# A change to a kernel

A Trainium2 kernel in raw Bass. Each change is traced through the code before it is run; then its result is given, and at the end why.

## The inputs

The reference program's inputs, by name, type and shape:

~~~text
x: float32 [64, 64, 1024]
itok_B_8_3872: int32 [64]
itok_B_0_7: int32 [64]
itok_B_0_2: int32 [64]
condB_codebook: float32 [64]
L0_cond_log_dt: float32 [64]
L0_cond_C: float32 [64, 64, 2]
L0_cond_log_A_real: float32 [64, 64]
L0_cond_A_imag: float32 [64, 64]
L0_cond_D: float32 [64]
L1_cond_W: float32 [1024, 1024]
L1_cond_Wr: float32 [8, 1024]
L1_cond_A: float32 [8, 16, 1024]
L1_cond_B: float32 [8, 1024, 16]
L2_cond_W: float32 [1024, 1024]
L2_cond_lora_A: float32 [5, 1024, 32]
L2_cond_lora_B_w: float32 [1024, 32]
L3_cond_weight: float32 [1024, 1024]
L3_cond_scale_log: float32 [1024, 8, 1]
L3_cond_lora_A: float32 [64, 1024]
L3_cond_lora_B: float32 [1024, 64]
~~~

## The kernel

This version passes the check below. Parts that the changes do not touch are left out, as marked.

~~~python
from contextlib import ExitStack
import math
import concourse.bass as bass
from concourse import mybir
F32 = mybir.dt.float32
F32R = mybir.dt.float32r
I32 = mybir.dt.int32
U32 = mybir.dt.uint32
ALU = mybir.AluOpType
ACT = mybir.ActivationFunctionType
AX_X = mybir.AxisListType.X
P = 128
BANK = 512
MAGIC = 12582912.0
LN2_HI, LN2_LO = 0.693145751953125, 1.42860682030941723e-6
TWO_PI = (6.28125, 0.0019350051879882812, 3.0199157663446e-07)
BIG = 3.0e38
def resid_stack_kernel(nc, x, lengths, languages, labels, codebook, log_dt, C_ri, log_A_real, A_imag, D_skip,
                       W1, Wr, A_lang, B_lang, W2, A_lab, B_lab, W3, scale_log, A3_lora, B3_lora, out):
    B, H, L = x.shape
    N = A_imag.shape[1]
    NC = L // P
    E, R, _ = A_lang.shape
    ER = E * R
    NL, _, RL = A_lab.shape
    LR = NL * RL
    R3 = A3_lora.shape[0]
    K_CODES = codebook.shape[0]
    HB = 2
    TILES = H // HB
    SPAN = 32
    LOWC = ER + E + LR
    C_H, C_LOG, C_LOW = L, L + ER, L + ER + E
    MW = L + LOWC
    EW = L + ER
    KP = 2 * P
    PARTS = P // SPAN
    MULT = SPAN + 2 * PARTS + 2
    assert (B, N, ER, LR, HB * B, L // SPAN) == (64, 64, 128, 160, P, SPAN)
    MT = EW // P
    kpad = nc.dram_tensor("kpad", [H, 2, KP], F32, kind="Internal").ap()
    cursor = [(nc.sbuf_base + 31) // 32 * 32]
    def place(name, shape, dt, at=None):
        off = cursor[0] if at is None else at
        size = 4 * math.prod(shape[1:])
        t = nc.alloc_sbuf_tensor_at(name, shape, dt, offset=off)
        cursor[0] = off + (size + 31) // 32 * 32
        return t
    QUARTERS = 4
    QO = L // QUARTERS
    QT_TILES = QO // P
    QCOLS = QT_TILES * L
    ident = place("ident", [P, P], F32)
    iota = place("iota", [P, K_CODES], F32)
# ... lines 55 to 65 left out
    region_carry = cursor[0]
# ... lines 67 to 73 left out
    cursor[0] = after_lowrank
    Bw3 = place("Bw3", [P, NC, 3 * RL], F32)
    A3 = [place("A3a", [P, NC, QO], F32)]
    region_q = cursor[0]
# ... lines 78 to 82 left out
    cb = place("cb", [P, K_CODES], F32)
# ... lines 84 to 89 left out
    scale3 = place("scale3", [P, NC, NC], F32)
    inv_scale3 = place("inv_scale3", [P, NC, NC], F32)
    assert cursor[0] <= nc.sbuf_usable_end, cursor[0]
    E1 = place("E1", [P, NC, EW], F32, at=region_m)
    A2 = place("A2", [P, NC, L], F32)
# ... lines 95 to 97 left out
    A3hh = place("A3hh", [2 * R3, L], F32R)
    A3lo = place("A3lo", [2 * R3, L], F32R)
    assert cursor[0] <= region_carry, (cursor[0], region_carry)
# ... lines 101 to 107 stand in the diff
    C_U, C_W, C_CHUNK = slice(SPAN, SPAN + PARTS), slice(SPAN + PARTS, SPAN + 2 * PARTS), SPAN + 2 * PARTS
    theta = place("theta", [P, H, MULT], F32, at=region_q)
    turns = place("turns", [P, H, MULT], F32)
# ... lines 111 to 117 left out
    Kh = place("Kh", [H, P], F32R)
    Kl = place("Kl", [H, P], F32R)
    assert cursor[0] <= region_q + 4 * (5 * QCOLS + 2 * 1024)
# ... lines 121 to 133 stand in the diff
    len_i = place("len_i", [P, B], I32)
    len_f = place("len_f", [P, B], F32)
    ids_i = place("ids_i", [P, 2], I32)
# ... lines 137 to 141 left out
    codesT = place("codesT", [K_CODES, 3, P], F32)
    sel = place("sel", [K_CODES, K_CODES], F32)
    assert cursor[0] <= region_carry + 4 * NC * EW
    CB = NC * B
    SB = CB - B
# ... lines 147 to 150 left out
    QB = place("QB", [P, HB, PARTS, SPAN], F32, at=at_quant3)
# ... lines 152 to 167 left out
    SL_ROWS = NC // HB
# ... lines 169 to 178 left out
    assert cursor[0] <= region_lowrank + 4 * NC * QO, (cursor[0], region_lowrank)
    with ExitStack() as ctx:
        bank = [ctx.enter_context(nc.psum_tensor(f"bank{n}", [P, BANK], F32)) for n in range(8)]
# ... lines 182 to 188 stand in the diff
            sem("consts_ready"), sem("pool_step"), sem("bw_ready"), sem("e1_ready"), sem("a2_ready"))
        dve_step, act_step, stage_full, stage_free = sem("dve_step"), sem("act_step"), sem("stage_full"), sem("stage_free")
        places_ready, sel_ready, early_done = sem("places_ready"), sem("sel_ready"), sem("early_done")
        nat_rem, nat_sin, nat4_ready = sem("nat_rem"), sem("nat_sin"), sem("nat4_ready")
        tab_rem, tab_sin, tab_pow, tab_out = sem("tab_rem"), sem("tab_sin"), sem("tab_pow"), sem("tab_out")
        exp_ready, exp_done, cols_ready, a3_pad = sem("exp_ready"), sem("exp_done"), sem("cols_ready"), sem("a3_pad")
        kern_full, kern_taken, kernT_full = sem("kern_full"), sem("kern_taken"), sem("kernT_full")
        kf_ready, kh_ready, kl_ready = sem("kf_ready"), sem("kh_ready"), sem("kl_ready")
        b3_hi, b3_lo = sem("b3_hi"), sem("b3_lo")
        quant_init, quant_done, v_used = sem("quant_init"), sem("quant_done"), sem("v_used")
        qt_full, qt_free, a3_ready = sem("qt_full"), sem("qt_free"), sem("a3_ready")
        m_full, m_taken, m_lo, lowrank_hi, lowrank_lo = sem("m_full"), sem("m_taken"), sem("m_lo"), sem("lowrank_hi"), sem("lowrank_lo")
        passed = {e: sem(f"waits_passed_{e}") for e in ("dve", "pool")}
        def hold(eng, name):
# ... lines 203 to 221 stand in the diff
        M_LAST = mno["m", LAST_Q, 0]
        def m_bank(n):
            return bank[2 + n % 6 if n < M_LAST else 4 + n % 4]
        def m_before(n):
            return max([k + 1 for k in range(n) if m_bank(k) is m_bank(n)], default=0)
        def stage(j):
            return bank[jobno[j] % 2]
        def m_parts(q, mt):
            cols = slice(q * QO, (q + 1) * QO)
# ... lines 231 to 265 left out
        with nc.Block() as block:
            @block.sync
            def _(sp):
# ... lines 269 to 272 left out
                def load_q(i):
                    sp.wait_ge(xq_done, HB * i)
                    load_x(i, X, x_loaded)
                def load_T(i):
                    sp.wait_ge(xT_done, HB * i)
                    load_x(i, XT, xt_loaded)
# ... lines 279 to 311 stand in the diff
                sp.wait_ge(consts_ready, 1)
                sp.dma_start(kpad[:, :, 0:P], zpad[:, :, :]).then_inc(kpad_stored, 16)
                sp.dma_start(Drow[:, :], D_skip.rearrange("(a h) -> a h", a=1)).then_inc(ld_d, 16)
                for it in range(NC):
                    sp.dma_start(LA[:, it, :, :], A_lab[:, it * P:(it + 1) * P, :].rearrange("l i r -> i l r")).then_inc(ld_la, 16)
# ... lines 317 to 354 left out
            def _(pool):
# ... lines 356 to 386 left out
                def step(ins):
                    n_step[0] += 1
                    ins.then_inc(pool_step, 1)
                    pool.wait_ge(pool_step, n_step[0])
# ... lines 391 to 400 left out
                pool.wait_ge(consts_ready, 1)
                def finish_quarter(q):
                    for t in range(QT_TILES):
                        pool.wait_ge(v_used, QT_TILES * q + t + 1)
# ... lines 405 to 430 stand in the diff
                    if j == ("lap", MT - 1):
                        pool.wait_ge(lowrank_hi, 3)
                        pool.tensor_tensor(Ml[:, :, C_H:C_LOW], AT[:, :, :], Mh[:, :, C_H:C_LOW].bitcast(F32), ALU.subtract).then_inc(lowrank_lo, 1)
                        pool.tensor_tensor(Ml[:, :, C_LOW:MW], LAp[:, 0:NC, :], Mh[:, :, C_LOW:MW].bitcast(F32), ALU.subtract).then_inc(lowrank_lo, 1)
# ... lines 435 to 441 left out
                    elif name == "m":
                        q, mt = which
                        n = mno[j]
                        pool.wait_ge(m_taken, n + 1)
                        rows, hi, lo = m_parts(q, mt)
                        if mt == MT:
                            rows = slice(2 * RL, 3 * RL)
                            lo = hi = hi[2 * RL:3 * RL, :]
                            pool.wait_ge(m_lo, n)
                            pool.wait_ge(a3_ready, QT_TILES * min(q + 2, QUARTERS))
# ... lines 452 to 458 stand in the diff
                            expand_b(0, first=True)
                            pool.wait_ge(qb_step, Q_STEPS)
                        elif j == ("m", LAST_Q, 4):
                            pool.wait_ge(tab_out, 1)
# ... lines 463 to 481 left out
            def _(pe):
# ... lines 483 to 576 left out
                def several(j, count, one):
                    if jobno[j] >= 2:
                        pe.wait_ge(stage_free, jobno[j] - 1)
                    for n in range(count):
                        last = one(stage(j), n)
# ... lines 582 to 590 stand in the diff
                        pe.wait_ge(b3_lo, 2)
                        pe.wait_ge(a3_pad, 1)
                    o = (q * QT_TILES + t) * P
                    cols = slice(half * BANK, (half + 1) * BANK)
                    factors = ((B3s[:, o:o + P], A3hh[:, cols]), (B3s[:, o:o + P], A3lo[:, cols]))
                    several(("delta", q, n), 2, lambda ps, m: pe.matmul(ps[:, :], *factors[m], start=(m == 0), stop=(m == 1)))
                def w2t(ot, half):
# ... lines 598 to 601 left out
                def codes_t():
                    pe.wait_ge(places_ready, 1)
                    src = (cbw[:, 3, :], tau[:, 0:K_CODES], cb[:, :])
                    several(("codesT",), 3, lambda ps, n: pe.transpose(ps[0:K_CODES, n * P:(n + 1) * P], src[n], ident[:, :]))
                def codes():
# ... lines 607 to 609 left out
                def nat4_t():
                    pe.wait_ge(nat4_ready, 1)
                    several(("nat4",), 4, lambda ps, n: pe.transpose(ps[:, n * H:(n + 1) * H], nat4[:, n, :], ident[0:H, 0:H]))
                def at(g):
                    if g == 0:
                        pe.wait_ge(ld_rank, 48)
                    several(("at", g), 4, lambda ps, n: pe.transpose(
# ... lines 617 to 632 stand in the diff
                                             start=(it == 0), stop=(it == NC - 1))
                    last.then_inc(qt_full, 1)
                def lap(mt):
# ... lines 636 to 640 left out
                def a3(q, n):
# ... lines 642 to 645 left out
                def kern():
# ... lines 647 to 649 left out
                    for h in range(H):
                        last = pe.matmul(bank[2][0:SPAN, PARTS * h:PARTS * (h + 1)], Vt[:, h, :], X1T[:, h, 0:PARTS], start=True, stop=True)
                    last.then_inc(kern_full, 1)
                def kern_transpose():
                    pe.wait_ge(kf_ready, 1)
                    for k in range(PARTS):
                        last = pe.transpose(bank[3][0:H, k * SPAN:(k + 1) * SPAN], Kt[:, k, :], ident[0:SPAN, 0:SPAN])
                    last.then_inc(kernT_full, 1)
                def m(q, mt):
# ... lines 659 to 666 left out
                        pe.wait_ge(m_taken, m_before(n))
                    rows = 3 * RL if mt == MT else P
                    for kt in range(NC):
# ... lines 670 to 676 stand in the diff
                    do[name](*which)
                    if j == ("m", LAST_Q, 4):
                        state_transpose(0, first=True)
# ... lines 680 to 703 left out
            def _(act):
# ... lines 705 to 785 left out
                def step(ins):
                    n_step[0] += 1
                    ins.then_inc(act_step, 1)
                    act.wait_ge(act_step, n_step[0])
                def take(j, out, in_, scale=1.0):
                    act.wait_ge(stage_full, jobno[j] + 1)
                    act.activation(out, in_, ACT.Copy, scale=scale).then_inc(stage_free, 1)
                def sines(k):
                    act.wait_ge(tab_rem, k + 1)
                    rows = slice(k * HH, (k + 1) * HH)
# ... lines 796 to 802 left out
                def state_columns():
# ... lines 804 to 808 left out
                    for hh, rows in enumerate((lo_n, hi_n)):
                        for n, (t, scale) in enumerate(((pow_r, 1.0), (pow_i, 1.0), (pow_i, -1.0))):
                            last = act.activation(coef[rows, :, :, n], t[rows, hh:H:HB, C_CHUNK:MULT], ACT.Copy, scale=scale)
                    last.then_inc(cols_ready, 1)
                def kernel_rows():
# ... lines 814 to 819 stand in the diff
                    step(act.activation(nat[:, 4, :], nat[:, 3, :], ACT.Sin, scale=0.5))
                    step(act.activation(nat[:, 5, :], nat[:, 3, :], ACT.Abs))
                    act.activation(nat[:, 6, :], nat[:, 5, :], ACT.Sin, bias=half_pi[0:H, 0:1], scale=-0.5).then_inc(nat_sin, 1)
                def init_quarter(q):
                    act.activation(qq[q][:, :, :].rearrange("p t k -> p (t k)"), cb[:, 0:1].to_broadcast([P, QCOLS]), ACT.Copy).then_inc(quant_init, 1)
# ... lines 825 to 853 stand in the diff
                    elif name == "wrt":
                        take(j, AT[:, :, ER:ER + E], stage(j)[:, 0:NC * E].rearrange("p (c e) -> p c e", c=NC))
                    elif name == "qt":
                        kt = which[0]
# ... lines 858 to 861 left out
                        s = 2 + 3 * (kt % 2)
                        act.wait_ge(qt_full, kt + 1)
# ... lines 864 to 871 stand in the diff
                        if mt == MT - 1:
                            act.wait_ge(stage_free, jobno[j] + 1)
                            act.activation(Mh[:, :, C_H:C_LOW], AT[:, :, :], ACT.Copy).then_inc(lowrank_hi, 1)
                            act.activation(Mh[:, :, C_LOW:MW], LAp[:, 0:NC, :], ACT.Copy).then_inc(lowrank_hi, 1)
# ... lines 876 to 881 left out
                    else:
                        q, mt = which
                        n = mno[j]
                        rows, hi, _ = m_parts(q, mt)
                        act.wait_ge(m_full, n + 1)
                        act.activation(hi, m_bank(n)[rows, 0:QO], ACT.Copy)
                        if n == 0:
                            act.wait_ge(lowrank_lo, 3)
# ... lines 890 to 898 stand in the diff
                        elif j == ("m", LAST_Q, 3):
                            for hh in range(HB):
# ... lines 901 to 932 left out
            def _(dve):
# ... lines 934 to 958 left out
                LEVELS = ((0, ODD, BEFORE_ODD), (1, slice(3, 4), slice(1, 2)), (1, slice(5, 6), slice(3, 4)), (0, EVEN, BEFORE_EVEN))
# ... lines 960 to 992 left out
                    def step(ins):
                        done[0] += 1
                        ins.then_inc(gate_step, 1)
                        dve.wait_ge(gate_step, GATE_STEPS * i + done[0])
# ... lines 997 to 1074 left out
                def step(ins):
                    n_step[0] += 1
                    ins.then_inc(dve_step, 1)
                    dve.wait_ge(dve_step, n_step[0])
                def exp_to(dst, src, rows, w):
                    t = [ex[0:rows, n, 0:w] for n in range(6)]
                    bits = ex_bits[0:rows, 0:w]
                    step(dve.tensor_scalar(t[0], src, -87.0, 88.0, ALU.max, ALU.min))
                    step(dve.tensor_scalar(t[1], t[0], 1.0 / math.log(2.0), MAGIC, ALU.mult, ALU.add))
                    step(dve.tensor_scalar(t[2], t[1], MAGIC, None, ALU.subtract))
                    step(dve.scalar_tensor_tensor(t[3], t[2], -LN2_HI, t[0], ALU.mult, ALU.add))
                    step(dve.scalar_tensor_tensor(t[4], t[2], -LN2_LO, t[3], ALU.mult, ALU.add))
                    step(dve.tensor_scalar(t[5], t[4], 1.0 / math.factorial(7), None, ALU.mult))
                    for n in range(6, 0, -1):
                        step(dve.scalar_tensor_tensor(t[5], t[5], 1.0 / math.factorial(n), t[4], ALU.add, ALU.mult))
                    step(dve.tensor_scalar(t[5], t[5], 1.0, None, ALU.add))
                    step(dve.tensor_scalar(bits, t[2], 127.0, float(1 << 23), ALU.add, ALU.mult))
                    step(dve.tensor_tensor(dst, t[5], bits.bitcast(F32), ALU.mult))
                def reduce_angle(dst, ang, tmp):
                    step(dve.tensor_scalar(tmp, ang, 1.0 / (2 * math.pi), MAGIC, ALU.mult, ALU.add))
                    step(dve.tensor_scalar(tmp, tmp, MAGIC, None, ALU.subtract))
                    step(dve.scalar_tensor_tensor(dst, tmp, -TWO_PI[0], ang, ALU.mult, ALU.add))
                    step(dve.scalar_tensor_tensor(dst, tmp, -TWO_PI[1], dst, ALU.mult, ALU.add))
                    return dve.scalar_tensor_tensor(dst, tmp, -TWO_PI[2], dst, ALU.mult, ALU.add)
# ... lines 1099 to 1127 left out
                for n, (lo_part, raw, hi_part) in enumerate(((B3s[R3:2 * R3, :], B3raw[R3:2 * R3, :], B3s[R3:2 * R3, :]),
                                                             (A3lo[0:R3, :], A3raw[0:R3, :], A3hh[0:R3, :]))):
                    dve.wait_ge(b3_hi, n + 1)
                    dve.tensor_tensor(lo_part, raw, hi_part.bitcast(F32), ALU.subtract).then_inc(b3_lo, 1)
# ... lines 1132 to 1191 stand in the diff
                step(dve.tensor_copy(held[:, 0:1], cb[:, 0:1]))
                step(dve.tensor_copy(held[:, 1:K_CODES], kept_code[:, 0:K_CODES - 1]))
                step(dve.tensor_tensor(kept_code, kept_code, held, ALU.subtract))
                rise = kept_code
                n_kept = dve.value_load(n_steps[0:1, 0:1], min_val=0, max_val=K_CODES - 1)
                CH = step_t.shape[2]
# ... lines 1198 to 1200 left out
                def rise_from(k, at, vf, qf, first):
# ... lines 1202 to 1208 left out
                    for c in range(n_ch):
                        cols = slice(c * CH, (c + 1) * CH)
# ... lines 1211 to 1214 left out
                for q in range(QUARTERS):
                    tiles = slice(q * QT_TILES, (q + 1) * QT_TILES)
                    vf, df, qf = (t[:, :, :].rearrange("p t k -> p (t k)") for t in (vq, dq[q % 2], qq[q]))
                    vg, qg = (t[:, :, :].rearrange("p t (g k) -> p (t g) k", g=NC) for t in (vq, qq[q]))
                    inv_g, scale_g = (t[:, tiles, :].rearrange("p t g -> p (t g)").unsqueeze(2).broadcast_to([P, groups, P])
                                      for t in (inv_scale3, scale3))
                    dve.wait_ge(stage_free, jobno[("delta", q, 2 * QT_TILES - 1)] + 1)
                    for t in range(QT_TILES):
                        dve.wait_ge(ld_w3[t], 16 * (q + 1))
                        step(dve.tensor_tensor(vq[:, t, :], vq[:, t, :], dq[q % 2][:, t, :], ALU.add))
                    step(dve.tensor_tensor(vg, vg, inv_g, ALU.mult))
                    dve.wait_ge(quant_init, q + 1)
# ... lines 1227 to 1343 left out
    shape = inputs["x"].shape
# ... lines 1345 to 1348 left out
~~~

## The check

Each version is built for the chip and then run in the instruction-level simulator with its race detector on. The run must end, and the outputs must be finite and agree with the reference within bounds. A version can fail by a data race, a semaphore race, a deadlock, NaN or inf, wrong values, a read of memory that it has not written, or a refusal by the build. The simulator fills memory that was never written with NaN and refuses most reads of bytes that still belong to an earlier tile. The race detector takes semaphore waits and drains, with what follows from them, as order. Queue order serves between TensorE's matmuls and transposes, except in the row-tile case below; on another engine it does not order a compute instruction's write after an earlier compute instruction's read, whatever the distance. It also counts as data races, when nothing orders them, two engines on one PSUM bank and 32-partition quadrant, reads included; two matmuls from different row tiles of one tiling mode into one bank and quadrant; and two Pool instructions in which different Q7 cores both read or both write the same 16 partitions, the cores being counted from each operand's start partition. A wait on an engine's compute instruction covers its earlier compute instructions. Most reads of SBUF or PSUM bytes last written under another tensor's name are refused, padding included.

## Change 1, to the kernel above

~~~diff
--- before.py
+++ after.py
@@ -101,7 +101,9 @@
     A3.append(place("A3b", [P, NC, QO], F32, at=region_lowrank))
     m32 = place("m32", [P, 2, QO], F32)
     assert cursor[0] <= after_lowrank
-    B3n = place("B3n", [P, NC, 2, R3], F32, at=region_q + 4 * (5 * QCOLS + 2 * 1024))
+    B3n = place("B3n", [P, NC, R3], F32, at=region_q + 4 * (5 * QCOLS + 2 * 1024))
+    nat = place("nat", [H, 16, N], F32)
+    assert cursor[0] <= region_q + 4 * (6 * QCOLS + 2 * 1024)
     B3raw = place("B3raw", [2 * R3, L], F32, at=region_q + 4 * (6 * QCOLS + 2 * 1024))
     A3raw = place("A3raw", [2 * R3, L], F32)
     HH = H // 2
@@ -121,13 +123,15 @@
     at_turns, at_expo = region_q + 4 * H * MULT, region_q + 12 * H * MULT
     toep = place("toep", [P, HB, 2, P], F32R, at=at_turns)
     Vt = place("Vt", [P, H, SPAN], F32, at=region_q - 4 * NC * QO)
-    nat = place("nat", [H, 16, N], F32, at=region_carry + 4 * 2 * EW)
-    logs = place("logs", [H, 1 + N], F32)
+    logs = place("logs", [H, 1 + N], F32, at=region_q + 4 * (4 * QCOLS + 2 * 1024))
     exps = place("exps", [H, 1 + N], F32)
     c_in = place("c_in", [H, N, 2], F32)
     nat4 = place("nat4", [H, 4, 2 * N], F32)
-    ex = place("ex", [P, 6, H + 1], F32)
-    ex_bits = place("ex_bits", [P, H + 1], I32)
+    nx = place("nx", [H, 7, 1 + N], F32)
+    nx_bits = place("nx_bits", [H, 1 + N], I32)
+    assert cursor[0] <= region_q + 4 * (5 * QCOLS + 2 * 1024)
+    ex = place("ex", [P, 6, NC * NC], F32, at=region_carry + 4 * 2 * EW)
+    ex_bits = place("ex_bits", [P, NC * NC], I32)
     A_nat = place("A_nat", [P, L], F32)
     Wr_nat = place("Wr_nat", [E, L], F32)
     BwIn = place("BwIn", [P, NC, RL], F32)
@@ -182,7 +186,8 @@
         def sem(name):
             return ctx.enter_context(nc.semaphore(name))
         ld_kgen, ld_codes, ld_ids, ld_d = sem("ld_kgen"), sem("ld_codes"), sem("ld_ids"), sem("ld_d")
-        ld_b3, ld_rank, ld_w1, ld_blang, ld_la = sem("ld_b3"), sem("ld_rank"), sem("ld_w1"), sem("ld_blang"), sem("ld_la")
+        ld_b3, ld_a3, ld_rank, ld_blang, ld_la = sem("ld_b3"), sem("ld_a3"), sem("ld_rank"), sem("ld_blang"), sem("ld_la")
+        ld_w1 = [sem(f"ld_w1_block{it}") for it in range(NC)]
         ld_w2, ld_w3 = [sem("ld_w2a"), sem("ld_w2b")], [sem(f"ld_w3_tile{t}") for t in range(QT_TILES)]
         kpad_stored = sem("kpad_stored")
         consts_ready, pool_step, bw_ready, e1_ready, a2_ready = (
@@ -203,19 +208,19 @@
             eng.sem_inc(passed[name], 1)
         def deltas(q):
             return [("delta", q, n) for n in range(2 * QT_TILES)]
-        order = [("b3t", 0), ("b3t", 1), ("codesT",)] + deltas(0) + [("w2t", 0, 0), ("w2t", 0, 1)]
-        between = {0: [("codes",)], 1: [("nat4",), ("at", 0), ("at", 1), ("wrt",)], 2: deltas(1), 5: deltas(2), NC - 1: deltas(3)}
+        order = [("b3t", 0), ("b3t", 1), ("w2t", 0, 0), ("w2t", 0, 1), ("qt0", 0), ("codesT",)] + deltas(0) + [("qt0", 1), ("codes",)]
+        between = {1: [("at", 0), ("at", 1), ("wrt",)], 2: deltas(1), 3: [("nat4",)], 5: deltas(2)}
         for kt in range(NC):
             if kt + 1 < NC:
                 order += [("w2t", kt + 1, 0), ("w2t", kt + 1, 1)]
             order += [("qt", kt)] + between.get(kt, [])
-        order += [("a3", 0, n) for n in range(4)] + [("lap", mt) for mt in range(MT)]
+        order += [("a3", 0, n) for n in range(4)] + [("lap", mt) for mt in range(MT)] + deltas(3)
         for q in range(QUARTERS):
             for mt in range(MT + 1):
                 order += [("m", q, mt)]
-                if q + 1 < QUARTERS and mt in (2, 4, 6, 8):
-                    order += [("a3", q + 1, mt // 2 - 1)]
-        jobs = [j for j in order if j[0] not in ("qt", "m")]
+                if q + 1 < QUARTERS and mt in (3, 5, 7, 8):
+                    order += [("a3", q + 1, (3, 5, 7, 8).index(mt))]
+        jobs = [j for j in order if j[0] not in ("qt0", "qt", "m")]
         jobno = {j: n for n, j in enumerate(jobs)}
         mno = {j: n for n, j in enumerate(j for j in order if j[0] == "m")}
         LAST_Q = QUARTERS - 1
@@ -279,33 +284,31 @@
                 def load_within(i):
                     sp.wait_ge(t0_done, HB * i)
                     load_toep(i)
-                for n in range(2):
-                    sp.dma_start(B3n[:, :, n, :], B3_lora.rearrange("(t p) r -> p t r", p=P)).then_inc(ld_b3, 16)
-                    sp.dma_start(A3raw[n * R3:(n + 1) * R3, :], A3_lora).then_inc(ld_b3, 16)
-                sp.dma_start(cb[:, :], bass.AP(codebook.tensor, 0, [[0, P], [1, K_CODES]])).then_inc(ld_codes, 16)
-                sp.dma_start(scale3[:, :, :], scale_log.rearrange("(t p) g a -> p t (g a)", p=P)).then_inc(ld_codes, 16)
-                sp.dma_start(logs[:, 0:1], log_dt.rearrange("(h a) -> h a", a=1)).then_inc(ld_kgen, 16)
-                sp.dma_start(logs[:, 1:1 + N], log_A_real).then_inc(ld_kgen, 16)
-                sp.dma_start(nat[:, 0, :], A_imag).then_inc(ld_kgen, 16)
-                sp.dma_start(c_in[:, :, :], C_ri).then_inc(ld_kgen, 16)
-                for ot in range(NC):
-                    sp.dma_start(E1[:, ot, 0:L], W1[ot * P:(ot + 1) * P, :]).then_inc(ld_w1, 16)
                 def load_w2(ot):
                     sp.dma_start(W2s[:, ot % 2, :], W2[ot * P:(ot + 1) * P, :]).then_inc(ld_w2[ot % 2], 16)
                 def load_w3(q, t):
                     sp.dma_start(vq[:, t, :], W3[q * QO + t * P:q * QO + (t + 1) * P, :]).then_inc(ld_w3[t], 16)
+                sp.dma_start(B3n[:, :, :], B3_lora.rearrange("(p t) r -> p t r", t=NC)).then_inc(ld_b3, 16)
+                sp.dma_start(cb[:, :], bass.AP(codebook.tensor, 0, [[0, P], [1, K_CODES]])).then_inc(ld_codes, 16)
                 load_w2(0)
-                load_w2(1)
-                for it in range(NC):
-                    sp.dma_start(E1[:, it, L:EW].rearrange("p (e r) -> p e r", e=E),
-                                 B_lang[:, it * P:(it + 1) * P, :].rearrange("e o r -> o e r")).then_inc(ld_blang, 16)
+                for n in range(2):
+                    sp.dma_start(A3raw[n * R3:(n + 1) * R3, :], A3_lora).then_inc(ld_a3, 16)
+                sp.dma_start(scale3[:, :, :], scale_log.rearrange("(t p) g a -> p t (g a)", p=P)).then_inc(ld_codes, 16)
                 for t in range(QT_TILES):
                     load_w3(0, t)
+                load_w2(1)
                 sp.dma_start(len_i[:, :], bass.AP(lengths.tensor, 0, [[0, P], [1, B]])).then_inc(ld_ids, 16)
                 for hh in range(HB):
                     rows = slice(hh * B, (hh + 1) * B)
                     sp.dma_start(ids_i[rows, 0:1], languages.rearrange("(b a) -> b a", a=1)).then_inc(ld_ids, 16)
                     sp.dma_start(ids_i[rows, 1:2], labels.rearrange("(b a) -> b a", a=1)).then_inc(ld_ids, 16)
+                for it in range(NC):
+                    sp.dma_start(E1[:, it, L:EW].rearrange("p (e r) -> p e r", e=E),
+                                 B_lang[:, it * P:(it + 1) * P, :].rearrange("e o r -> o e r")).then_inc(ld_blang, 16)
+                sp.dma_start(logs[:, 0:1], log_dt.rearrange("(h a) -> h a", a=1)).then_inc(ld_kgen, 16)
+                sp.dma_start(logs[:, 1:1 + N], log_A_real).then_inc(ld_kgen, 16)
+                sp.dma_start(nat[:, 0, :], A_imag).then_inc(ld_kgen, 16)
+                sp.dma_start(c_in[:, :, :], C_ri).then_inc(ld_kgen, 16)
                 sp.dma_start(A_nat[:, :], A_lang.rearrange("e r d -> (e r) d")).then_inc(ld_rank, 16)
                 sp.dma_start(Wr_nat[:, :], Wr).then_inc(ld_rank, 16)
                 sp.dma_start(BwIn[:, :, :], B_lab.rearrange("(t p) r -> p t r", p=P)).then_inc(ld_rank, 16)
@@ -405,26 +408,118 @@
                         rounded = qq[q][:, t, :].rearrange("p (g k) -> p g k", g=NC)
                         step(pool.tensor_tensor(rounded, rounded, scale3[:, q * QT_TILES + t, :].unsqueeze(2).broadcast_to([P, NC, P]), ALU.mult))
                     pool.tensor_tensor(qq[q][:, :, :], qq[q][:, :, :], dq[q % 2][:, :, :], ALU.add).then_inc(quant_done, 1)
-                pool.wait_ge(ld_b3, 64)
-                pool.tensor_tensor(A3lo[R3:, :], A3raw[R3:, :], A3raw[R3:, :], ALU.subtract).then_inc(a3_pad, 1)
-                pool.wait_ge(a3_pad, 1)
-                pool.wait_ge(ld_w1, 16 * NC)
-                for it in range(NC):
+                def madd(out, a, scale, b):
+                    step(pool.tensor_scalar(nx[:, 6, 0:out.shape[1]], a, scale, None, ALU.mult))
+                    step(pool.tensor_tensor(out, nx[:, 6, 0:out.shape[1]], b, ALU.add))
+                def exp_to(dst, src, w):
+                    t = [nx[:, n, 0:w] for n in range(6)]
+                    bits = nx_bits[:, 0:w]
+                    step(pool.tensor_scalar(t[0], src, -87.0, 88.0, ALU.max, ALU.min))
+                    step(pool.tensor_scalar(t[1], t[0], 1.0 / math.log(2.0), MAGIC, ALU.mult, ALU.add))
+                    step(pool.tensor_scalar(t[2], t[1], MAGIC, None, ALU.subtract))
+                    madd(t[3], t[2], -LN2_HI, t[0])
+                    madd(t[4], t[2], -LN2_LO, t[3])
+                    step(pool.tensor_scalar(t[5], t[4], 1.0 / math.factorial(7), None, ALU.mult))
+                    for n in range(6, 0, -1):
+                        step(pool.tensor_scalar(t[5], t[5], 1.0 / math.factorial(n), None, ALU.add))
+                        step(pool.tensor_tensor(t[5], t[5], t[4], ALU.mult))
+                    step(pool.tensor_scalar(t[5], t[5], 1.0, None, ALU.add))
+                    step(pool.tensor_scalar(bits, t[2], 127.0, float(1 << 23), ALU.add, ALU.mult))
+                    step(pool.tensor_tensor(dst, t[5], bits.bitcast(F32), ALU.mult))
+                dt, eA, Aim = exps[:, 0:1], exps[:, 1:1 + N], nat[:, 0, :]
+                dtA_re, dtA_im = nat[:, 1, :], nat[:, 2, :]
+                Er, Ei, Cr, Ci = nat[:, 9, :], nat[:, 10, :], c_in[:, :, 0], c_in[:, :, 1]
+                num_r, num_i, t0, t1, den = (nat[:, k, :] for k in (11, 12, 13, 14, 15))
+                def nat_angles():
+                    pool.wait_ge(ld_kgen, 64)
+                    exp_to(exps[:, :], logs[:, :], 1 + N)
+                    step(pool.tensor_scalar(dtA_re, eA, dt, -1.0, ALU.mult, ALU.mult))
+                    step(pool.tensor_scalar(dtA_im, Aim, dt, None, ALU.mult))
+                    rem_n, turn_n = nat[:, 3, :], nat[:, 7, :]
+                    step(pool.tensor_scalar(turn_n, dtA_im, 1.0 / (2 * math.pi), MAGIC, ALU.mult, ALU.add))
+                    step(pool.tensor_scalar(turn_n, turn_n, MAGIC, None, ALU.subtract))
+                    madd(rem_n, turn_n, -TWO_PI[0], dtA_im)
+                    madd(rem_n, turn_n, -TWO_PI[1], rem_n)
+                    step(pool.tensor_scalar(turn_n, turn_n, -TWO_PI[2], None, ALU.mult))
+                    pool.tensor_tensor(rem_n, rem_n, turn_n, ALU.add).then_inc(nat_rem, 1)
+                    pool.wait_ge(nat_rem, 1)
+                def nat_step():
+                    sh, ch, mag = nat[:, 4, :], nat[:, 6, :], nat[:, 8, :]
+                    exp_to(mag, dtA_re, N)
+                    pool.wait_ge(nat_sin, 1)
+                    step(pool.tensor_tensor(Er, sh, sh, ALU.mult))
+                    step(pool.tensor_scalar(Er, Er, -2.0, 1.0, ALU.mult, ALU.add))
+                    step(pool.tensor_tensor(Er, Er, mag, ALU.mult))
+                    step(pool.tensor_scalar(Er, Er, 1.0, None, ALU.subtract))
+                    step(pool.tensor_tensor(Ei, sh, ch, ALU.mult))
+                    step(pool.tensor_scalar(Ei, Ei, 2.0, None, ALU.mult))
+                    step(pool.tensor_tensor(Ei, Ei, mag, ALU.mult))
+                def nat_products():
+                    step(pool.tensor_tensor(t0, Cr, Er, ALU.mult))
+                    step(pool.tensor_tensor(t1, Ci, Ei, ALU.mult))
+                    step(pool.tensor_tensor(num_r, t0, t1, ALU.subtract))
+                    step(pool.tensor_tensor(t0, Cr, Ei, ALU.mult))
+                    step(pool.tensor_tensor(t1, Ci, Er, ALU.mult))
+                    step(pool.tensor_tensor(num_i, t0, t1, ALU.add))
+                    step(pool.tensor_tensor(t0, eA, eA, ALU.mult))
+                    step(pool.tensor_tensor(t1, Aim, Aim, ALU.mult))
+                    step(pool.tensor_tensor(den, t0, t1, ALU.add))
+                def nat_columns():
+                    lo_n, hi_n = slice(0, N), slice(N, 2 * N)
+                    for s in range(2):
+                        cols = slice(s * N, (s + 1) * N)
+                        step(pool.tensor_copy(nat4[:, 0, cols], dtA_re))
+                        step(pool.tensor_copy(nat4[:, 1, cols], dtA_im))
+                    step(pool.tensor_tensor(t0, num_i, Aim, ALU.mult))
+                    step(pool.tensor_tensor(t1, num_r, eA, ALU.mult))
+                    step(pool.tensor_tensor(t0, t0, t1, ALU.subtract))
+                    step(pool.tensor_scalar(t0, t0, 2.0, None, ALU.mult))
+                    step(pool.tensor_tensor(t0, t0, den, ALU.divide))
+                    step(pool.tensor_copy(nat4[:, 2, lo_n], t0))
+                    step(pool.tensor_scalar(nat4[:, 3, hi_n], t0, -1.0, None, ALU.mult))
+                    step(pool.tensor_tensor(t0, num_r, Aim, ALU.mult))
+                    step(pool.tensor_tensor(t1, num_i, eA, ALU.mult))
+                    step(pool.tensor_tensor(t0, t0, t1, ALU.add))
+                    step(pool.tensor_scalar(t0, t0, 2.0, None, ALU.mult))
+                    step(pool.tensor_tensor(t0, t0, den, ALU.divide))
+                    step(pool.tensor_copy(nat4[:, 3, lo_n], t0))
+                    pool.tensor_copy(nat4[:, 2, hi_n], t0).then_inc(nat4_ready, 1)
+                    pool.wait_ge(nat4_ready, 1)
+                def e1_diagonal(it):
+                    pool.wait_ge(ld_w1[it], 16)
                     d = E1[:, it, it * P:(it + 1) * P]
                     pool.tensor_tensor(d, d, ident[:, :], ALU.add).then_inc(e1_ready, 1)
-                for it in range(NC):
+                def a2_diagonal(it):
                     pool.wait_ge(stage_free, jobno[("w2t", it, it // 4)] + 1)
                     d = A2[:, it, it * P:(it + 1) * P]
                     pool.tensor_tensor(d, d, ident[:, :], ALU.add).then_inc(a2_ready, 1)
-                    if it == 0:
-                        pool.wait_ge(ld_blang, 16 * NC)
-                        pool.tensor_scalar(E1[:, :, L:EW], E1[:, :, L:EW], 2.0, None, ALU.mult).then_inc(e1_ready, 1)
-                    if it == 1:
-                        pool.wait_ge(ld_rank, 48)
-                        for n in range(3):
-                            pool.tensor_scalar(Bw3[:, :, n * RL:(n + 1) * RL], BwIn[:, :, :], 0.5, None, ALU.mult).then_inc(bw_ready, 1)
-                    if it == NC - 3:
-                        finish_quarter(0)
+                e1_diagonal(0)
+                e1_diagonal(1)
+                pool.wait_ge(ld_a3, 32)
+                pool.tensor_tensor(A3lo[R3:, :], A3raw[R3:, :], A3raw[R3:, :], ALU.subtract).then_inc(a3_pad, 1)
+                pool.wait_ge(a3_pad, 1)
+                a2_diagonal(0)
+                for it in range(2, NC):
+                    e1_diagonal(it)
+                pool.wait_ge(ld_blang, 16 * NC)
+                pool.tensor_scalar(E1[:, :, L:EW], E1[:, :, L:EW], 2.0, None, ALU.mult).then_inc(e1_ready, 1)
+                a2_diagonal(1)
+                pool.wait_ge(e1_ready, NC + 1)
+                nat_angles()
+                a2_diagonal(2)
+                pool.wait_ge(ld_rank, 48)
+                for n in range(3):
+                    pool.tensor_scalar(Bw3[:, :, n * RL:(n + 1) * RL], BwIn[:, :, :], 0.5, None, ALU.mult).then_inc(bw_ready, 1)
+                pool.wait_ge(bw_ready, 3)
+                nat_step()
+                a2_diagonal(3)
+                nat_products()
+                a2_diagonal(4)
+                nat_columns()
+                a2_diagonal(5)
+                finish_quarter(0)
+                a2_diagonal(6)
+                a2_diagonal(7)
                 finish_quarter(1)
                 for j in order:
                     name, *which = j
@@ -452,7 +547,7 @@
                         pool.tensor_tensor(lo, m32[rows, n % 2, :], hi.bitcast(F32), ALU.subtract).then_inc(m_lo, 1)
                         if mt == MT:
                             pool.wait_ge(m_lo, n + 1)
-                        if j == ("m", 0, 4):
+                        if j == ("m", 0, 8):
                             finish_quarter(2)
                         if j == ("m", LAST_Q, 2):
                             pool.wait_ge(cols_ready, 1)
@@ -582,9 +677,9 @@
                     last.then_inc(stage_full, 1)
                 def b3t(g):
                     if g == 0:
-                        pe.wait_ge(ld_b3, 64)
+                        pe.wait_ge(ld_b3, 16)
                     several(("b3t", g), 4, lambda ps, n: pe.transpose(
-                        ps[0:2 * R3, n * P:(n + 1) * P], B3n[:, 4 * g + n, :, :].rearrange("p n r -> p (n r)"), ident[:, :]))
+                        ps[0:R3, n * P:(n + 1) * P], B3n[:, 4 * g + n, :], ident[:, :]))
                 def delta(q, n):
                     t, half = n // 2, n % 2
                     if q == 0 and n == 0:
@@ -617,16 +712,24 @@
                         ps[:, n * P:(n + 1) * P], A_nat[:, (4 * g + n) * P:(4 * g + n + 1) * P], ident[:, :]))
                 def wrt():
                     several(("wrt",), NC, lambda ps, c: pe.transpose(ps[:, c * E:(c + 1) * E], Wr_nat[:, c * P:(c + 1) * P], ident[0:E, 0:E]))
+                def qt0(part):
+                    if part == 0:
+                        pe.wait_ge(a2_ready, 1)
+                        pe.wait_ge(stage_free, jobno[("w2t", 0, 1)] + 1)
+                    for it in range(part * NC // 2, (part + 1) * NC // 2):
+                        pe.wait_ge(e1_ready, it + 1)
+                        for n in range(2):
+                            pe.matmul(bank[2 + n][:, :], A2[:, it, 0:P], E1[:, it, n * BANK:(n + 1) * BANK], start=(it == 0), stop=(it == NC - 1))
                 def qt(kt):
-                    if kt == 0:
-                        pe.wait_ge(e1_ready, NC)
                     pe.wait_ge(a2_ready, kt + 1)
                     pe.wait_ge(stage_free, jobno[("w2t", kt, 1)] + 1)
                     if kt >= 2:
                         pe.wait_ge(qt_free, kt - 1)
                     s = 2 + 3 * (kt % 2)
                     for n, (a, b) in enumerate(((0, BANK), (BANK, L), (L, EW))):
-                        if kt == 0 and a == L:
+                        if kt == 0 and a < L:
+                            continue
+                        if kt == 0:
                             pe.wait_ge(e1_ready, NC + 1)
                         for it in range(NC):
                             last = pe.matmul(bank[s + n][:, 0:b - a], A2[:, it, kt * P:(kt + 1) * P], E1[:, it, a:b],
@@ -670,7 +773,7 @@
                         lhs = Bw3[:, kt, :] if mt == MT else QT[:, kt, mt * P:(mt + 1) * P]
                         last = pe.matmul(m_bank(n)[0:rows, 0:QO], lhs, A3[q % 2][:, kt, :], start=(kt == 0), stop=(kt == NC - 1))
                     last.then_inc(m_full, 1)
-                do = dict(b3t=b3t, delta=delta, w2t=w2t, codesT=codes_t, codes=codes, nat4=nat4_t, at=at, wrt=wrt, qt=qt, lap=lap,
+                do = dict(b3t=b3t, delta=delta, w2t=w2t, codesT=codes_t, codes=codes, nat4=nat4_t, at=at, wrt=wrt, qt0=qt0, qt=qt, lap=lap,
                           a3=a3, m=m)
                 for j in order:
                     name, *which = j
@@ -814,6 +917,8 @@
                     act.activation(Vt[lo_n, :, :], pow_r[lo_n, :, 0:SPAN], ACT.Copy)
                     act.activation(Vt[hi_n, :, :], pow_i[hi_n, :, 0:SPAN], ACT.Copy).then_inc(cols_ready, 1)
                 lo_n, hi_n = slice(0, N), slice(N, 2 * N)
+                for it in range(NC):
+                    act.dma_start(E1[:, it, 0:L], W1[it * P:(it + 1) * P, :]).then_inc(ld_w1[it], 16)
                 def nat_sine():
                     act.wait_ge(nat_rem, 1)
                     act.wait_ge(consts_ready, 1)
@@ -825,29 +930,34 @@
                 for j in order:
                     name, *which = j
                     if name == "b3t":
-                        take(j, B3raw[:, which[0] * BANK:(which[0] + 1) * BANK], stage(j)[0:2 * R3, :], scale=0.5)
+                        blocks = slice(4 * which[0], 4 * which[0] + 4)
+                        act.wait_ge(stage_full, jobno[j] + 1)
+                        for rows in (slice(0, R3), slice(R3, 2 * R3)):
+                            last = act.activation(B3raw[rows, :].rearrange("r (p t) -> r t p", t=NC)[:, blocks, :],
+                                                  stage(j)[0:R3, :].rearrange("r (t p) -> r t p", t=4), ACT.Copy, scale=0.5)
+                        last.then_inc(stage_free, 1)
                         if which[0] == 1:
                             act.wait_ge(stage_free, jobno[j] + 1)
                             act.activation(B3s[:, :], B3raw[:, :], ACT.Copy).then_inc(b3_hi, 1)
-                            act.wait_ge(ld_b3, 64)
+                            act.wait_ge(ld_a3, 32)
                             act.activation(A3hh[:, :], A3raw[:, :], ACT.Copy).then_inc(b3_hi, 1)
                     elif name == "delta":
                         q, n = which
                         if n == 0 and q >= 2:
                             act.wait_ge(quant_done, q - 1)
                         take(j, dq[q % 2][:, n // 2, n % 2 * BANK:(n % 2 + 1) * BANK], stage(j)[:, :])
+                        if (q, n) == (0, 2 * QT_TILES - 1):
+                            init_quarter(0)
                     elif name == "w2t":
                         ot, half = which
                         take(j, A2[:, 4 * half:4 * half + 4, ot * P:(ot + 1) * P], stage(j)[:, :].rearrange("p (t k) -> p t k", t=4))
-                        if j == ("w2t", 1, 1):
-                            nat_sine()
                     elif name == "codesT":
                         take(j, codesT[:, :, :], stage(j)[0:K_CODES, 0:3 * P].rearrange("p (n k) -> p n k", n=3))
-                        init_quarter(0)
                     elif name == "codes":
                         take(j, steps[:, :, :], stage(j)[:, 0:2 * K_CODES].rearrange("p (n k) -> p n k", n=2))
                     elif name == "nat4":
                         take(j, tabs[:, :, :], stage(j)[:, 0:4 * H].rearrange("p (q h) -> p q h", q=4))
+                        init_quarter(1)
                     elif name == "at":
                         g = which[0]
                         take(j, AT[:, 4 * g:4 * g + 4, 0:ER], stage(j)[:, :].rearrange("p (c e) -> p c e", c=4))
@@ -864,8 +974,12 @@
                         act.activation(QT[:, kt, 0:BANK], bank[s][:, :], ACT.Copy)
                         act.activation(QT[:, kt, BANK:L], bank[s + 1][:, :], ACT.Copy)
                         act.activation(QT[:, kt, L:EW], bank[s + 2][:, 0:ER], ACT.Copy).then_inc(qt_free, 1)
-                        if kt in (3, 4, 6):
-                            init_quarter((3, 4, 6).index(kt) + 1)
+                        if kt == 1:
+                            nat_sine()
+                        elif kt in (4, 6):
+                            init_quarter(kt // 2)
+                    elif name == "qt0":
+                        pass
                     elif name == "lap":
                         mt = which[0]
                         take(j, LAp[:, mt, :], stage(j)[:, 0:LR])
@@ -890,9 +1004,9 @@
                         if n >= 2:
                             act.wait_ge(m_lo, n - 1)
                         act.activation(m32[rows, n % 2, :], m_bank(n)[rows, 0:QO], ACT.Copy).then_inc(m_taken, 1)
-                        if j == ("m", 2, 4):
+                        if j == ("m", 2, 5):
                             sines(0)
-                        elif j == ("m", 2, 6):
+                        elif j == ("m", 2, 7):
                             exponentials()
                         elif j == ("m", LAST_Q, 2):
                             state_columns()
@@ -1132,60 +1246,15 @@
                 flat = scale3[:, :, :].rearrange("p t g -> p (t g)")
                 exp_to(flat, flat, P, NC * NC)
                 step(dve.reciprocal(inv_scale3[:, :, :], scale3[:, :, :]))
-                dve.wait_ge(ld_kgen, 64)
-                exp_to(exps[:, :], logs[:, :], H, 1 + N)
-                dt, eA, Aim = exps[:, 0:1], exps[:, 1:1 + N], nat[:, 0, :]
-                step(dve.tensor_scalar(nat[:, 1, :], eA, dt, -1.0, ALU.mult, ALU.mult))
-                step(dve.tensor_scalar(nat[:, 2, :], Aim, dt, None, ALU.mult))
-                dtA_re, dtA_im = nat[:, 1, :], nat[:, 2, :]
-                reduce_angle(nat[:, 3, :], dtA_im, nat[:, 7, :]).then_inc(nat_rem, 1)
-                exp_to(nat[:, 8, :], dtA_re, H, N)
-                dve.wait_ge(stage_free, jobno[("codesT",)] + 1)
-                dve.wait_ge(consts_ready, 1)
-                dve.tensor_scalar(sel[:, :], iota[0:K_CODES, :], codesT[:, 0, 0:1], None, ALU.is_equal).then_inc(sel_ready, 1)
-                dve.wait_ge(nat_sin, 1)
-                sh, ch, mag = nat[:, 4, :], nat[:, 6, :], nat[:, 8, :]
-                step(dve.scalar_tensor_tensor(nat[:, 9, :], sh, -2.0, sh, ALU.mult, ALU.mult))
-                step(dve.scalar_tensor_tensor(nat[:, 9, :], nat[:, 9, :], 1.0, mag, ALU.add, ALU.mult))
-                step(dve.tensor_scalar(nat[:, 9, :], nat[:, 9, :], 1.0, None, ALU.subtract))
-                step(dve.scalar_tensor_tensor(nat[:, 10, :], sh, 2.0, ch, ALU.mult, ALU.mult))
-                step(dve.tensor_tensor(nat[:, 10, :], nat[:, 10, :], mag, ALU.mult))
-                Er, Ei, Cr, Ci = nat[:, 9, :], nat[:, 10, :], c_in[:, :, 0], c_in[:, :, 1]
-                num_r, num_i, t0, t1, t2 = (nat[:, k, :] for k in (11, 12, 13, 14, 15))
-                step(dve.tensor_tensor(t0, Cr, Er, ALU.mult))
-                step(dve.tensor_tensor(t1, Ci, Ei, ALU.mult))
-                step(dve.tensor_tensor(num_r, t0, t1, ALU.subtract))
-                step(dve.tensor_tensor(t0, Cr, Ei, ALU.mult))
-                step(dve.tensor_tensor(t1, Ci, Er, ALU.mult))
-                step(dve.tensor_tensor(num_i, t0, t1, ALU.add))
-                step(dve.tensor_tensor(t0, eA, eA, ALU.mult))
-                step(dve.tensor_tensor(t1, Aim, Aim, ALU.mult))
-                step(dve.tensor_tensor(t0, t0, t1, ALU.add))
-                step(dve.reciprocal(t2, t0))
-                step(dve.tensor_tensor(t0, num_i, Aim, ALU.mult))
-                step(dve.tensor_tensor(t1, num_r, eA, ALU.mult))
-                step(dve.tensor_tensor(t0, t0, t1, ALU.subtract))
-                lo_n, hi_n = slice(0, N), slice(N, 2 * N)
-                step(dve.scalar_tensor_tensor(nat4[:, 2, lo_n], t0, 2.0, t2, ALU.mult, ALU.mult))
-                step(dve.scalar_tensor_tensor(nat4[:, 3, hi_n], t0, -2.0, t2, ALU.mult, ALU.mult))
-                step(dve.tensor_tensor(t0, num_r, Aim, ALU.mult))
-                step(dve.tensor_tensor(t1, num_i, eA, ALU.mult))
-                step(dve.tensor_tensor(t0, t0, t1, ALU.add))
-                step(dve.scalar_tensor_tensor(nat4[:, 3, lo_n], t0, 2.0, t2, ALU.mult, ALU.mult))
-                step(dve.scalar_tensor_tensor(nat4[:, 2, hi_n], t0, 2.0, t2, ALU.mult, ALU.mult))
-                for s in range(2):
-                    cols = slice(s * N, (s + 1) * N)
-                    step(dve.tensor_copy(nat4[:, 0, cols], dtA_re))
-                    last = dve.tensor_copy(nat4[:, 1, cols], dtA_im)
-                    if s == 0:
-                        step(last)
-                last.then_inc(nat4_ready, 1)
                 dve.wait_ge(ld_ids, 80)
                 step(dve.tensor_copy(len_f[:, :], len_i[:, :]))
                 step(dve.tensor_tensor(mask[:, :, :], lidx[:, :, :], len_f[:, :].unsqueeze(1).broadcast_to([P, NC, B]), ALU.is_lt))
                 step(dve.tensor_copy(ids_f[:, :], ids_i[:, :]))
                 step(dve.tensor_scalar(langbias[:, :], iota[:, 0:E], ids_f[:, 0:1], 5.0, ALU.is_equal, ALU.mult))
                 dve.tensor_scalar(labsel[:, :], iota[:, 0:NL], ids_f[:, 1:2], None, ALU.is_equal).then_inc(early_done, 1)
+                dve.wait_ge(stage_free, jobno[("codesT",)] + 1)
+                dve.wait_ge(consts_ready, 1)
+                dve.tensor_scalar(sel[:, :], iota[0:K_CODES, :], codesT[:, 0, 0:1], None, ALU.is_equal).then_inc(sel_ready, 1)
                 dve.wait_ge(stage_free, jobno[("codes",)] + 1)
                 kept_tau, kept_code = steps[:, 0, :], steps[:, 1, :]
                 held = step_t[:, 0, 0:K_CODES]
~~~

### Trace

1. The hunks in order.
 - Placements: `B3n` loses its copy axis. `nat` goes behind it in quant slot 5. `logs`, `exps`, `c_in`, `nat4`, new `nx` and `nx_bits` go to slot 4. `ex` shrinks to 64 columns at `region_carry + 4 * 2 * EW`.
 - Semaphores: new `ld_a3`, and `ld_w1` per block.
 - `order`: `qt0` parts, `nat4` after `qt` 3, `deltas(3)` after `lap`, `a3` at mt 3, 5, 7, 8.
 - SP loads reordered, with W1 loads moved to ACT.
 - Pool: the nat arithmetic moves here, and the E1/A2 diagonals are interleaved with the `a3_pad` subtract.
 - Pool `finish_quarter(2)` moves to m(0, 8).
 - PE: `b3t` gives R3 rows; `qt0` uses banks 2 and 3; `qt(0)` does only its third block.
 - ACT: `b3t` copies rows twice, and the init and sine calls move.
 - DVE: the nat block is removed, and `sel` comes after `early_done`.

2. Slot sizes. QO = 256, QT_TILES = 2, QCOLS = 2048, so a slot is 8192 bytes. With H = N = 64 (the old `H + 1` width had to hold 1 + N), slot 4 holds 288 + 288 + 512 + 2048 + 1824 + 288 = 5248 bytes. This fits. `nat` takes 4096 bytes and `B3n` 32*R3 bytes, and the assert bounds both.

3. Do the quarter inits overwrite live nat data? If the unseen `qq` placements follow the slots, `init_quarter(1)` writes slot 4. It follows the `nat4` take, which waits `stage_full`. PE waited `nat4_ready` there, and Pool raised that after its last nat read. `init_quarter(2)` at kt 4 is later still. ACT's own reads of `nat` reach Pool by `nat_sin` and come back by the same chain. `B3n` is read only by `b3t`, whose take waits `stage_full`. These close.

4. Layout under QT. The removed tensors and the smaller `ex` and `ex_bits` shift `A_nat` and its successors down by 7296 bytes. Relative to QT[:, 2], `ex` is 0..1536, `ex_bits` ends at 1792, `A_nat` at 5888, and `Wr_nat` at 9984. A QT row is 4608 bytes, so `A_nat` now lies under kt 2 and 3. Its readers `at` 0 and 1 come in `between[1]`, and ACT takes them before qt 2. `BwIn` is read before `pool.wait_ge(bw_ready, 3)`, ahead of a2_diagonal(3). DVE's use of `ex` and `len_i` precedes `sel_ready`, which PE needs for `codes`; ACT takes `codes` before qt(0). Closed for the printed names. The names of lines 137 to 141 cannot be followed.

5. Is there a cycle around `qt0`? Part 0 waits `a2_ready` 1 and `e1_ready` 1 to 4. Pool's a2_diagonal(0) waits for w2t(0, 0), which precedes `qt0` on PE. It also waits `ld_a3`, an SP load. E1 diagonals 2 to 7 then need only `ld_w1[it]`, and ACT issues all eight loads before its job loop. Part 1 waits `e1_ready` 8. No cycle.

6. Banks 2 and 3 across the gap: part 0 starts at `it == 0` and part 1 stops at `it == 7`. The jobs between use `bank[jobno % 2]`, so banks 0 and 1. `qt(0)` then writes bank 4 and raises `qt_full`. The Trainium skill states that matmuls complete in program order, so this wait covers banks 2 and 3.

7. nat chain. Pool runs nat_angles after a2_diagonal(1). ACT runs `nat_sine` after its qt 1 copies, and PE can do qt(1) with `a2_ready` 2. a2_diagonal(2) needs w2t(2, 0), which ACT takes before qt 1. a2_diagonal(4) needs w2t(4, 1), issued before `nat4`. ACT's delta(2, 0) waits `quant_done` 1, from finish_quarter(0) after a2_diagonal(5), whose w2t(5, 1) comes earlier. No cycle. Each arithmetic step waits `pool_step`, and operands are SBUF, never PSUM.

8. `b3t` mapping: `"(p t) r -> p t r"` puts row p*8 + t in block t. ACT writes `"r (p t) -> r t p"`, so column p*8 + t gets its own row. Both copies read the same stage rows 0:R3. Values agree.

9. Now the Pool neighbours of the pad subtract:
 `e1_diagonal(0)`, `e1_diagonal(1)`, `pool.wait_ge(ld_a3, 32)`, `pool.tensor_tensor(A3lo[R3:, :], A3raw[R3:, :], A3raw[R3:, :], ALU.subtract).then_inc(a3_pad, 1)`, `pool.wait_ge(a3_pad, 1)`.
 The diagonal add reads and writes all 128 partitions from partition 0, so core k handles 16k to 16k + 15. The pad's operands start at partition R3. By the check, cores are counted from each operand's start, so core 0 handles R3 to R3 + 15. With R3 = 64, core 0 reads and writes partitions 64 to 79, while the diagonal add does so there with core 4.

10. Does a wait separate them? `e1_diagonal` waits `ld_w1[it]` before its add and only increments `e1_ready` after it. `ld_a3` is raised by two SP loads of `A3raw`, and none of the printed SP lines near them waits `e1_ready`. The first Pool wait on `e1_ready` is for NC + 1, after all the E1 diagonals. The wait on `a3_pad` stands behind the pad and orders only what follows. The Trainium skill (GPSIMD reference) states that consecutive Pool instructions are not a barrier between Q7 cores. The pair is unordered.

11. Do different bytes save it? The listed conflict includes two cores both reading the same 16 partitions, which is no byte conflict, so it appears to go by partitions. In the `m` branch, the operation with rows from 2*RL is fenced on both sides, by `pool.wait_ge(m_lo, n)` before and `pool.wait_ge(m_lo, n + 1)` after. In the old code the pad came ahead of every E1 add, with its own wait between them. The change put two unfenced full-height adds ahead of it. R3 is `A3_lora.shape[0]`, 64 by the printed inputs, and any positive multiple of 16 makes the cores differ.

12. Remaining places. a3 and `sines(0)` shift together: a3(3, 0) now follows m(2, 3), and sines(0) at m(2, 5) still precedes a3(3, 1). For m(0, 8), finish_quarter(2) needs DVE quarter 2, whose deltas and init are earlier in `order`. The `sel` move keeps its `codesT` wait. Nothing fails here.

13. Forecast: the fault met first is the unordered Pool pair, e1_diagonal(0) and (1) against the `a3_pad` subtract. It is present on every schedule because no wait lies between them. The remaining doubt is whether the detector also asks for common bytes. A data race is expected.

Verdict before the run: it fails with a data race (chance of passing: 17 in 100).

### Result

The version was refused by the build.

~~~text
AssertionError: tensor_tensor on nc.gpsimd: divide with in0 dt.float32, in1 dt.float32 and out dt.float32 has no Pool-engine datapath: with a floating-point out the Pool engine runs only pow, or add, subtract and mult on floating-point inputs (neuron-cc: NCC_IBIR766 "the Pool engine only supports pow/add/subtract/mult for float TensorTensor", or NCC_IXCG966 / NCC_IXCG083 when in0 is a 32- or 64-bit integer); use nc.vector.tensor_tensor
  line 1415, in kernel: resid_stack_kernel(nc, *args)
  line 357, in resid_stack_kernel: @block.gpsimd
  line 518, in _: nat_columns()
  line 477, in nat_columns: step(pool.tensor_tensor(t0, t0, den, ALU.divide))
~~~

## Trying a fix

The message refuses `step(pool.tensor_tensor(t0, t0, den, ALU.divide))` in `nat_columns`: both inputs and the output are F32, and for a floating-point output a Pool `tensor_tensor` has only pow, add, subtract and mult. The change set this off by moving the nat arithmetic from `dve`, where `dve.reciprocal(t2, t0)` was followed by products, to `pool` with two divides; the second, before `nat4[:, 3, lo_n]`, is the same slip. A repair has to supply 1/den without a Pool divide. Vector can invert `den` in place and Pool can multiply. Ahead of its quarter loop the Vector wait might hold up SP loads, so it goes before the `quant_init` wait of quarter 1, which already needs the `nat4` take. The unfenced pad of steps 9 and 10 also gets its missing wait.

~~~diff
--- before.py
+++ after.py
@@ -196,4 +196,5 @@
         places_ready, sel_ready, early_done = sem("places_ready"), sem("sel_ready"), sem("early_done")
         nat_rem, nat_sin, nat4_ready = sem("nat_rem"), sem("nat_sin"), sem("nat4_ready")
+        den_ready, den_inverted = sem("den_ready"), sem("den_inverted")
         tab_rem, tab_sin, tab_pow, tab_out = sem("tab_rem"), sem("tab_sin"), sem("tab_pow"), sem("tab_out")
         exp_ready, exp_done, cols_ready, a3_pad = sem("exp_ready"), sem("exp_done"), sem("cols_ready"), sem("a3_pad")
@@ -464,5 +465,6 @@
                     step(pool.tensor_tensor(t0, eA, eA, ALU.mult))
                     step(pool.tensor_tensor(t1, Aim, Aim, ALU.mult))
-                    step(pool.tensor_tensor(den, t0, t1, ALU.add))
+                    pool.tensor_tensor(den, t0, t1, ALU.add).then_inc(den_ready, 1)
+                    pool.wait_ge(den_ready, 1)
                 def nat_columns():
                     lo_n, hi_n = slice(0, N), slice(N, 2 * N)
@@ -475,5 +477,6 @@
                     step(pool.tensor_tensor(t0, t0, t1, ALU.subtract))
                     step(pool.tensor_scalar(t0, t0, 2.0, None, ALU.mult))
-                    step(pool.tensor_tensor(t0, t0, den, ALU.divide))
+                    pool.wait_ge(den_inverted, 1)
+                    step(pool.tensor_tensor(t0, t0, den, ALU.mult))
                     step(pool.tensor_copy(nat4[:, 2, lo_n], t0))
                     step(pool.tensor_scalar(nat4[:, 3, hi_n], t0, -1.0, None, ALU.mult))
@@ -482,5 +485,5 @@
                     step(pool.tensor_tensor(t0, t0, t1, ALU.add))
                     step(pool.tensor_scalar(t0, t0, 2.0, None, ALU.mult))
-                    step(pool.tensor_tensor(t0, t0, den, ALU.divide))
+                    step(pool.tensor_tensor(t0, t0, den, ALU.mult))
                     step(pool.tensor_copy(nat4[:, 3, lo_n], t0))
                     pool.tensor_copy(nat4[:, 2, hi_n], t0).then_inc(nat4_ready, 1)
@@ -496,4 +499,5 @@
                 e1_diagonal(0)
                 e1_diagonal(1)
+                pool.wait_ge(e1_ready, 2)
                 pool.wait_ge(ld_a3, 32)
                 pool.tensor_tensor(A3lo[R3:, :], A3raw[R3:, :], A3raw[R3:, :], ALU.subtract).then_inc(a3_pad, 1)
@@ -1293,4 +1297,7 @@
                         step(dve.tensor_tensor(vq[:, t, :], vq[:, t, :], dq[q % 2][:, t, :], ALU.add))
                     step(dve.tensor_tensor(vg, vg, inv_g, ALU.mult))
+                    if q == 1:
+                        dve.wait_ge(den_ready, 1)
+                        dve.reciprocal(nat[:, 15, :], nat[:, 15, :]).then_inc(den_inverted, 1)
                     dve.wait_ge(quant_init, q + 1)
                     base = n_step[0]
~~~

No floating-point divide is left on Pool, and two semaphores order the add, the reciprocal and the products. The reciprocal precedes the `quant_init` wait that already depends on `nat4`, so no printed cycle appears. A cycle would need a left-out wait of Vector's quarter 0 on later Pool work. The `e1_ready` wait closes the pad pair. The removed Vector names and the left-out placements may still hide another fault. Chance of passing: 62 in 100.

The patched version failed with a data race.

~~~text
RaceCondition: Serialization hazard (Pool instruction with Q7 core 4 reading SBUF partitions 64-79 then Pool instruction with Q7 core 0 reading SBUF partitions 64-79): the earlier instruction is Pool instruction #151 and engine Pool is only synchronized with Pool instructions through #150 when the current instruction issues; two Q7 cores both reading, or both writing, the same 16 SBUF partitions at the same time can corrupt data and hang the Pool engine (seen on trn2 hardware). Make the Pool engine wait for the earlier instruction's completion before it issues the current one.
Earlier instruction:
I-1347 :  PL TensorTensor wait:S[pool_step]>=94 out=[dt.float32@quant2_72_set:[[2048, 128], [1, 2048]]] in=[dt.float32@quant2_72_set:[[2048, 128], [1, 2048]], dt.float32@dq0_67_set:[[2048, 128], [1, 2048]]] op=AluOpType.add  update:S[quant_done]++1
Current instruction:
[cut]
~~~

### A second try, on top of the first

The refused Pool divide is gone: the build now ends, the simulator reaches the m jobs, and a second fault that the refusal hid shows. Instruction #151 is the last add of `finish_quarter`, the one that raises `quant_done`, with operands from partition 0, so core 4 reads partitions 64-79. The current instruction is cut from the message. Likely it is the Pool subtract of m(0, 9): at mt == MT its rows start at 2*RL, RL being 32 if core 0 is to read 64-79. Its fence `pool.wait_ge(m_lo, n)` covers work only up to m(0, 8)'s subtract. The change moved `finish_quarter(2)` from m(0, 4) to behind that subtract, outside the fence. A repair can wait for the add itself; placed in `finish_quarter`, the wait serves quarters 0 to 2.

~~~diff
--- before.py
+++ after.py
@@ -410,4 +410,5 @@
                         step(pool.tensor_tensor(rounded, rounded, scale3[:, q * QT_TILES + t, :].unsqueeze(2).broadcast_to([P, NC, P]), ALU.mult))
                     pool.tensor_tensor(qq[q][:, :, :], qq[q][:, :, :], dq[q % 2][:, :, :], ALU.add).then_inc(quant_done, 1)
+                    pool.wait_ge(quant_done, q + 1)
                 def madd(out, a, scale, b):
                     step(pool.tensor_scalar(nx[:, 6, 0:out.shape[1]], a, scale, None, ALU.mult))
~~~

Each quarter raises `quant_done` once, as the `q - 1` wait on the Activation side presumes, so `q + 1` covers the add just issued, and Pool then issues the 64-row operation with nothing of the quarter in flight. The wait rests only on Pool's own instruction and cannot close a cycle. The risk is a further fault in the later m jobs, the shifted sines or left-out lines, which the run has not yet reached. Chance of passing: 69 in 100.

The patched version passed the check.

The run confirms the two patches together in the check; the patched version was not run on a chip. With the reciprocal on Vector the refusal is gone, and with the wait on `quant_done` the reported race is gone. The message's current instruction is cut, so that it is the subtract of m(0, 9) is inferred from the order of the code and from the cores and partitions named. No run tested the `e1_ready` wait alone. `finish_quarter` now waits in each of its three calls, quarters 0 to 2, though the run showed one pair. "64-row operation" is wrong: with RL = 32, the slice starts at row 64 and holds 32 rows.

## Why change 1 failed

The rule for the refusal comes from the message: a Pool `tensor_tensor` with a floating-point output has no divide. No semaphore, schedule or data value enters. Before the change, `step(dve.reciprocal(t2, t0))` stood on the vector engine and products followed it.

The second rule is the check's: two Pool instructions in which different Q7 cores both read or both write the same 16 partitions need a wait or an explicit drain that covers the earlier one's completion. The Trainium skill (GPSIMD Engine Reference) states that consecutive Pool instructions are no barrier between the cores. With `finish_quarter(2)` at m(0, 4), the subtracts of m(0, 4)'s successors raised `m_lo` behind its last add. The wait on `m_lo` at mt == MT therefore covered that add. With `finish_quarter(2)` behind the subtract of m(0, 8), no printed wait between the add and the subtract of m(0, 9) covers it.

On a chip. The build refuses this version, so no program exists and nothing reaches a chip.

The trace in hindsight. Step 7 went wrong. It passed the moved arithmetic with "operands are SBUF, never PSUM", which tests memory only. The ALU operation of each new Pool instruction was assumed legal, though the diff prints `ALU.divide` on Pool twice beside the removed `dve.reciprocal`. Step 7 also says each arithmetic step waits `pool_step`; the last ones wait `nat_rem` and `nat4_ready` instead, which is harmless.

Step 12 missed the second fault. It tested the move of `finish_quarter(2)` to m(0, 8) for its inputs only and wrote "Nothing fails here". Step 11 had called the operation at 2*RL fenced on both sides, but the wait before it counts `m_lo`, and the moved add comes after the last subtract that it counts.

Step 13 ranked a race first, but a refusal while the kernel is built precedes any simulated access. The suspicion of steps 9 to 11 was never run by itself: both tries carried `pool.wait_ge(e1_ready, 2)` before the pad subtract, so no result proves or clears that pair. The sizes in steps 2 and 4 recount correctly with H = 64.

To carry over. When arithmetic moves from the vector engine to Pool, check each instruction's ALU operation with its dtypes, as well as its memory and waits; a float `tensor_tensor` with `ALU.divide` is refused there. When Pool work moves behind the last increment that a later wait counts, check the start partitions of its new neighbour, because that wait no longer covers it.
